# A change to a kernel

A Trainium2 kernel in raw Bass. Each change is traced through the code before it is run; then its result is given, and at the end why.

## The inputs

From the reference program:

~~~python
kernel_name = 'mk_adj_preln_d4_adj_r2_356be4'
~~~

The reference program's inputs, by name, type and shape:

~~~text
x: float32 [2048, 512]
adj: float32 [2048, 2048]
L0_gnn_W_seq: float32 [512, 512]
L0_gnn_a1: float32 [32]
L0_gnn_a2: float32 [32]
L0_gnn_W_out: float32 [512, 512]
L0_gnn_b_out: float32 [512]
L1_gnn_W: float32 [8, 512, 64]
L1_gnn_a1: float32 [8, 64]
L1_gnn_a2: float32 [8, 64]
L1_gnn_W1: float32 [256, 512]
L1_gnn_b1: float32 [256]
L1_gnn_W2: float32 [128, 256]
L1_gnn_b2: float32 [128]
L1_gnn_W3: float32 [256, 128]
L1_gnn_b3: float32 [256]
L1_gnn_W4: float32 [512, 256]
L1_gnn_b4: float32 [512]
L2_gnn_adj_scaling_factor: float32 []
L2_gnn_weight: float32 [512, 512]
L2_gnn_wgt_alpha: float32 []
L2_gnn_act_alpha: float32 []
L2_gnn_act_alpha2: float32 []
~~~

## The kernel

This version passes the check below. Parts that the changes do not touch are left out, as marked.

~~~python
from contextlib import ExitStack, contextmanager
import numpy as np
import concourse.bass as bass
from concourse import mybir
ALU = mybir.AluOpType
ACT = mybir.ActivationFunctionType
AXX = mybir.AxisListType.X
dt = mybir.dt
F32, F16, BF16, U8, I8, I32, FP8 = dt.float32, dt.float16, dt.bfloat16, dt.uint8, dt.int8, dt.int32, dt.float8e4
ds = bass.ds
P = 128
N, D = 2048, 512
NT = N // P
KT = D // P
CH = 4
NC = NT // CH
# ... lines 17 to 60 left out
def prepare(nc, k):
    H = k.heads[0]
    with ExitStack() as ctx:
# ... lines 64 to 68 left out
        av = sb("av0", [P, 2, D], F32)
        prod = [k.V[:, NT - KT * (j + 1):NT - KT * j, :] for j in range(2)]
# ... lines 71 to 78 left out
        x_in = [sem(f"x_in{c}") for c in range(NC)]
        consts, setup, cleared, wl_in, sc_in = (sem(f"s_{n}") for n in ("consts", "setup", "cleared", "wl_in", "sc_in"))
        ab_made, a_turned, a_taken, a8_made = (sem(f"s_{n}") for n in ("ab_made", "adj_turned", "adj_taken", "a8_made"))
        multiplied, folded = sem("s_multiplied"), sem("s_folded")
# ... lines 83 to 88 left out
        def _(sp):
            def tokens(c):
                sp.dma_start(k.X[:, CH * c:CH * c + CH, :], k.x[CW * c:CW * c + CW, :].rearrange("(t p) n -> p t n", p=P)).then_inc(x_in[c], 16)
            tokens(0)
            sp.dma_start(w[:], k.w[0].rearrange("(k p) n -> p k n", p=P)).then_inc(wl_in, 16)
            for j in range(2):
                sp.dma_start(av[:, j, :], k.a[0][j].unsqueeze(0).to_broadcast([P, D])).then_inc(wl_in, 16)
# ... lines 96 to 99 left out
            for i, ap in enumerate((k.s_adj, k.s_wgt, k.s_act, k.s_act2)):
                sp.dma_start(k.scal[:, i:i + 1], ap.unsqueeze(0).to_broadcast([P, 1])).then_inc(sc_in, 16)
            with sp.Fori(1, NC) as c:
                for s in range(CH):
                    sp.wait_ge(ab_made, 4 * c + (s - 3))
                    sp.wait_ge(a8_made, 4 * c + (s - 3))
                    sp.dma_start(stage[s][:], k.adj[ds(512 * c + 128 * s, P), :]).then_inc(adj_in[s], 16)
            sp.wait_ge(sc_in, 64)
        @block.gpsimd
        def _(pool):
# ... lines 110 to 117 left out
            pool.tensor_tensor(prod[1], w[:], av[:, 1, :].unsqueeze(1).to_broadcast([P, KT, D]), ALU.mult).then_inc(multiplied, 1)
# ... lines 119 to 127 left out
        def _(dve):
            def statistics(t):
                dve.wait_ge(x_in[t // CH], 16)
                dve.bn_stats(k.bn6[:, t, :], k.X[:, t, :]).then_inc(stats, 1)
# ... lines 132 to 155 left out
            dve.tensor_tensor(prod[0], w[:], av[:, 0, :].unsqueeze(1).to_broadcast([P, KT, D]), ALU.mult).then_inc(folded, 1)
# ... lines 157 to 159 left out
            fold(dve, k, 0, 0, prod[0]).then_inc(folded, 1)
            for_pe(0)
            dve.wait_ge(multiplied, 1)
            fold(dve, k, 0, 1, prod[1]).then_inc(folded, 1)
# ... lines 164 to 180 left out
            dve.tensor_scalar(k.ecol[:, NT:2 * NT], k.ecol[:, 0:NT], -1.0, 1.0, ALU.mult, ALU.add)
        @block.scalar
        def _(act):
# ... lines 184 to 188 left out
            def normed(t):
# ... lines 190 to 193 left out
                act.activation(h[t % 2][:], k.X[:, t, :], ACT.Relu, bias=k.nmr[:, t:t + 1], scale=k.rstd[:, t:t + 1]).then_inc(h_made, 1)
# ... lines 195 to 255 left out
def chunk_norm(dve, k, c, stats, stats_in, did, sd_made, scale=None):
# ... lines 257 to 259 left out
    for t in range(CH * c, CH * c + CH):
        last = dve.bn_aggr(k.mv[:, t, :], k.bn6[:, t, :])
    last.then_inc(stats_in, 1)
    dve.wait_ge(stats_in, c + 1)
    did(dve.tensor_scalar(k.rv[:, cs], k.mv[:, cs, 1], EPS, None, ALU.add))
# ... lines 265 to 270 left out
def fold(dve, k, i, j, prod):
    H = k.heads[i]
    for f in range(KT):
        last = dve.tensor_reduce(k.wab[:, i, f, 32 * j:32 * j + H], prod[:, f, :].rearrange("p (h d) -> p h d", h=H), AXX, ALU.add)
    return last
def ln_finish(k, act, dve, s_var, s_sd, did=None):
# ... lines 277 to 280 left out
    dve.tensor_scalar(k.rv[:], k.mv[:, :, 1], EPS, None, ALU.add).then_inc(s_var, 1)
# ... lines 282 to 285 left out
def newton(dve, did, r, v, tmp):
    did(dve.tensor_tensor(tmp, r, r, ALU.mult))
    did(dve.tensor_tensor(tmp, tmp, v, ALU.mult))
    did(dve.tensor_scalar(tmp, tmp, -0.5, 1.5, ALU.mult, ALU.add))
    did(dve.tensor_tensor(r, r, tmp, ALU.mult))
LN_STEPS = 6
def project(nc, k, i):
    H = k.heads[i]
    with ExitStack() as ctx:
        sb, pb, sem = scope(nc, ctx)
        w = k.w1
# ... lines 297 to 318 left out
        def _(sp):
            def both(c, s):
                sp.dma_start(S8[s][:], k.a8_dram[ds(CW * c + P * s, P), :]).then_inc(s8_in[s], 16)
                sp.dma_start(AT[s][:], k.at8_dram[:, ds(CH * c + s, 1), :].rearrange("p t n -> p (t n)")).then_inc(s8_in[s], 16)
            for s in range(CH):
                both(0, s)
            with sp.Fori(0, NC - 1) as c:
                for s in range(CH):
                    sp.wait_ge(s8_diag, 4 * c + (s + 1))
                    sp.dma_start(k.s8_dram[ds(CW * c + P * s, P), :], S8[s][:]).then_inc(s8_out[s], 16)
# ... lines 329 to 338 left out
        def _(act):
            v_taken.fill(act)
            def norm_to(t, b):
# ... lines 342 to 344 left out
                act.activation(h[b][:], k.X[:, ds(t, 1), :].rearrange("p t n -> p (t n)"), ACT.Relu,
                               bias=k.nmr[:, ds(t, 1)], scale=k.rstd[:, ds(t, 1)]).then_inc(h_ready, 1)
            def values(t, b):
                act.wait_ge(v_ready, t + 1)
                act.activation(k.V[:, ds(t, 1), :].rearrange("p t n -> p (t n)"), psV[b][:], ACT.Copy).then_inc(v_taken.sem, 1)
            def degrees(t, s):
# ... lines 351 to 357 left out
                act.activation(k.deg[:, ds(t, 1)], dsum[:], ACT.Copy).then_inc(deg_moved, 1)
# ... lines 359 to 372 left out
        def _(dve):
# ... lines 374 to 377 left out
            def symmetric(c, s):
                t = 4 * c + s
                a = S8[s][:].bitcast(FP8)
                b = S8[s][:, ds(t * P, P)].bitcast(FP8)
                dve.wait_ge(s8_in[s], 32 * c + 32)
                dve.tensor_tensor(a, a, AT[s][:].bitcast(FP8), ALU.add, saturate=False).then_inc(s8_sum, 1)
                dve.wait_ge(s8_sum, t + 1)
                dve.tensor_tensor(b, b, I4[:], ALU.add, saturate=False).then_inc(s8_diag, 1)
            def chunk(c, b):
# ... lines 387 to 397 left out
                dve.tensor_reduce(hs[:, ds(c, 1), :].rearrange("p c k -> p (c k)"), hT[b][:], AXX, ALU.add).then_inc(s_ms, 1)
                dve.wait_ge(r_ready, c + 1)
                dve.tensor_copy(k.arow[0:H, ds(CW * c, CW)], psR[b][0:H, :])
                dve.tensor_copy(k.brow[0:H, ds(CW * c, CW)], psR[b][32:32 + H, :]).then_inc(r_taken.sem, 1)
# ... lines 402 to 404 left out
            dve.tensor_tensor(hs[:, 0:2, :], hs[:, 0:2, :], hs[:, 2:4, :], ALU.add).then_inc(s_ms, 1)
            dve.wait_ge(s_ms, NC + 1)
            dve.tensor_tensor(hs[:, 0, :], hs[:, 0, :], hs[:, 1, :], ALU.add).then_inc(s_ms, 1)
# ... lines 408 to 444 left out
def factors(nc, k, i):
    H = k.heads[i]
    POOL_TILES = 5
    with ExitStack() as ctx:
# ... lines 449 to 455 left out
        if i == 0:
# ... lines 457 to 460 left out
            AT, E = k.AT8[:].bitcast(I32), empty[:].bitcast(I32).unsqueeze(1)
# ... lines 462 to 467 left out
        def _(dve):
# ... lines 469 to 482 left out
            did(dve.tensor_tensor(tb[:], psB[:], mxb[:].to_broadcast([P, NT, H]), ALU.subtract))
            did(dve.tensor_tensor(t0[:], psA[:], mxb[:].to_broadcast([P, NT, H]), ALU.add))
# ... lines 485 to 490 left out
            if i == 0:
# ... lines 492 to 497 left out
                dve.tensor_tensor(AT[:, 0:n], AT[:, 0:n], E.to_broadcast([P, n, N // 4]), ALU.bitwise_or)
        @block.gpsimd
        def _(pool):
            if i == 0:
# ... lines 502 to 504 left out
                pool.tensor_tensor(AT[:, NT - n:NT], AT[:, NT - n:NT], E.to_broadcast([P, n, N // 4]), ALU.add)
# ... lines 506 to 529 left out
def attend(nc, k, i):
# ... lines 531 to 540 left out
    with ExitStack() as ctx:
# ... lines 542 to 574 left out
        def _(sp):
            def load(n, j, head):
# ... lines 577 to 579 left out
                sp.dma_start(abc[u][:], k.a_dram[ds(head, 1), u * HW:(u + 1) * HW].to_broadcast([P, HW])).then_inc(a_in[u], 16)
# ... lines 581 to 586 left out
        def _(act):
# ... lines 588 to 598 left out
            def step(n, j, h, head):
                u = j % U
                for g in range(G):
                    if running(n):
# ... lines 603 to 607 left out
                        for jt in range(g * GT + on_dve[g], (g + 1) * GT):
                            last = act.activation(neg[u][:, jt, :].bitcast(I8), abc[u][:], ACT.Sign,
                                                  bias=k.bc[:, 0, jt, ds(head, 1)])
# ... lines 611 to 621 left out
        def _(dve):
# ... lines 623 to 629 left out
            def step(n, j, h, head):
# ... lines 631 to 645 left out
                if running(n):
                    for g in range(G + 2):
                        if g == 0:
                            dve.wait_ge(a_in[u], 16 * head + 16)
                        if g < G:
                            if started(n, U):
                                group_free(dve, n, g)
                            for jt in range(g * GT, g * GT + on_dve[g]):
                                last = dve.tensor_scalar(neg[u][:, jt, :], abc[u][:], k.bc[:, 1, jt, ds(head, 1)], EDGE,
# ... lines 655 to 666 left out
                if running(n, 2) and not k.merge_on_pool[i]:
                    out_ps.over(dve, G * (n - 2) + G - 1)
                    r = raw[u][:].rearrange("p t s l w -> p (t s) l w")
                    dve.scalar_tensor_tensor(r[:, :, 0, :], r[:, :, 1, :], 1.0 / LO, r[:, :, 0, :], ALU.mult,
                                             ALU.add).then_inc(merged, 1)
# ... lines 672 to 679 left out
        def _(pool):
            def scale(h):
                if started(h, 1):
                    pool.wait_ge(v_lo, h)
                for s in range(2):
                    col = k.cc[:, s, :, ds(h, 1)]
                    pool.tensor_tensor(vf[:, :, s, 0:DH], k.V[:, :, ds(h * DH, DH)], col.to_broadcast([P, NT, DH]), ALU.mult)
# ... lines 687 to 691 left out
            def step(n, j, h, head):
                u = j % U
                v = 1 - u
                if running(n, 3):
                    prev = head - 1 - v
                    r = raw[v]
                    if k.merge_on_pool[i]:
# ... lines 699 to 703 left out
                        pool.tensor_tensor(q[:, :, 0, :], q[:, :, 0, :], q[:, :, 1, :], ALU.add).then_inc(merged, 1)
                    pool.wait_ge(merged, n - 2)
                    for s in range(2):
                        last = pool.tensor_tensor(r[:, :, s, 0, :], r[:, :, s, 0, :],
                                                  k.rc[:, s, v * IT:(v + 1) * IT, ds(prev, 1)].to_broadcast([P, IT, W]), ALU.mult)
                    last.then_inc(scaled, 1)
                    pool.wait_ge(scaled, n - 2)
                    pool.tensor_tensor(tot[:], r[:, :, 0, 0, :], r[:, :, 1, 0, :], ALU.add).then_inc(summed, 1)
                if u == 1 and running(n) and h:
                    rest(head + 1, 1 - j // 2)
                for g in k.on_pool[i]:
                    if running(n):
# ... lines 716 to 718 left out
                        pool.tensor_tensor(pos[u][:].bitcast(I32)[:, q:q + GT],
                                           k.AT8[:].bitcast(I32)[:, sl, u * HW // 4:(u + 1) * HW // 4],
                                           neg[u][:].bitcast(I32)[:, sl], ALU.add).then_inc(pos_pool, 1)
                if running(n, 3):
                    pool.wait_ge(inverted, n - 2)
                    pool.tensor_tensor(k.V[:, v * IT:(v + 1) * IT, ds((head - 1 - v) * DH, DH)], tot[:, :, 0:DH],
                                       inv[:].to_broadcast([P, IT, DH]), ALU.mult).then_inc(stored, 1)
# ... lines 726 to 743 left out
                            g = c // GT
                            if t == 0 and c % GT == 0:
                                pe.wait_ge(cut, G * n + g + 1)
                                for done, groups in ((pos_dve, k.comp_dve[i]), (pos_pool, k.on_pool[i])):
                                    if g in groups:
                                        pe.wait_ge(done, len(groups) * n + groups.index(g) + 1)
                                passed(pe, pe_passed)
                            whole = g not in cg
                            if whole:
                                m = k.AT8[:, c, u * HW + t * P:u * HW + (t + 1) * P]
                            else:
                                m = pos[u][:, cg.index(g) * GT + c % GT, t * P:(t + 1) * P]
                            pe.matmul(ps[:, t, 0:2 * W], m.bitcast(FP8), pair[b][:, c, 0].rearrange("p l w -> p (l w)"),
                                      start=(c == 0), stop=(c == NT - 1), skip_group_check=True)
                            width = 2 if whole else 1
                            last = pe.matmul(ps[:, t, 2 * W * (2 - width):4 * W], neg[u][:, c, t * P:(t + 1) * P].bitcast(FP8),
                                             pair[b][:, c, S - width:S].rearrange("p s l w -> p (s l w)"),
                                             start=False, stop=(c == NT - 1), skip_group_check=True)
                            if t == IT - 1 and c % GT == GT - 1 and g < G - 1:
                                last.then_inc(group_used, 1)
                        if t % 2:
                            last.then_inc(rows_done, 1)
def run(eng, step, H):
    for n in range(4):
        step(n, n, True, n // 2)
    with every(eng, 2, H - 2, 2) as h0:
        for j in range(4):
            step(2 * h0 + j, j, True, h0 + j // 2)
    for n in range(2 * H - 4, 2 * H + 3):
        step(n, n % 4, n // 2 + 1 < H, n // 2)
def finish0(nc, k):
    with ExitStack() as ctx:
        sb, pb, sem = scope(nc, ctx)
        w = sb("wout", [P, KT, D], F32)
        bias = sb("bout", [P, D], F32)
        o = [sb(f"o0_{s}", [P, D], F32) for s in range(2)]
        oT = [sb(f"o0T_{s}", [P, KT, P], F32) for s in range(2)]
        z = [sb(f"z0_{s}", [P, D], F32) for s in range(2)]
        e = [sb(f"e0_{s}", [P, D], F32) for s in range(2)]
        psT = [pb(f"o_psT{s}", [P, KT, P]) for s in range(2)]
        psO = [pb(f"o_psO{s}", [P, D]) for s in range(2)]
        w_in, x_out = sem("o_w_in"), sem("o_x_out")
        x_in = [sem(f"o_x_in{c}") for c in range(NC)]
        o_copied, t_done, p_done, z_made, m_made, x_made, st_made = (
            sem(f"o_{n}") for n in ("copied", "turned", "product", "z", "m", "x", "stats"))
        r_made = sem("o_r")
        av = sb("av1", [P, 2, D], F32)
        prod = [sb(f"prod1_{j}", [P, KT, D], F32) for j in range(2)]
        w1_in, multiplied, stats_in, ln, sd_made = (sem(f"o_{n}") for n in ("w1_in", "multiplied", "stats_in", "ln", "sd"))
        wt = sb("wt", [P, KT, D], F32)
        sq = sb("wt_squares", [P, KT * D], BF16)
        st = sb("wstat", [P, 8], F32)
        psW = pb("w_ps", [P, 2])
        w2_in, wsum, wsq, wtot, wsteps, wroot = (sem(n) for n in ("w2_in", "w_sums", "w_squares", "w_totals", "w_steps", "w_root"))
        wflat = wt[:].rearrange("p k n -> p (k n)")
        oT_taken, e_taken = Ring(sem("o_T_taken"), 2), Ring(sem("o_e_taken"), 2)
        block = ctx.enter_context(nc.Block())
        @block.sync
        def _(sp):
            sp.dma_start(w[:], k.w_out.rearrange("(k p) n -> p k n", p=P)).then_inc(w_in, 16)
            sp.dma_start(bias[:], k.b_out.unsqueeze(0).to_broadcast([P, D])).then_inc(w_in, 16)
            for c in range(NC):
                sp.dma_start(k.X[:, CH * c:CH * c + CH, :], k.x[CW * c:CW * c + CW, :].rearrange("(t p) n -> p t n", p=P)).then_inc(x_in[c], 16)
            sp.dma_start(k.w1[:], k.w[1].rearrange("(k p) n -> p k n", p=P)).then_inc(w1_in, 16)
            for j in range(2):
                sp.dma_start(av[:, j, :], k.a[1][j].unsqueeze(0).to_broadcast([P, D])).then_inc(w1_in, 16)
            sp.dma_start(wt[:], k.w2.rearrange("(k p) n -> p k n", p=P)).then_inc(w2_in, 16)
            with sp.Fori(0, NC) as c:
                sp.wait_ge(x_made, 4 * c + 4)
                sp.dma_start(k.x1_dram[ds(CW * c, CW), :].rearrange("(t p) n -> p t n", p=P),
                             k.X[:, ds(4 * c, 4), :]).then_inc(x_out, 16)
            sp.wait_ge(x_out, 16 * NC)
        @block.gpsimd
        def _(pool):
            def tile(c, s, first):
                t = 4 * c + s
                if not (first and s < 2):
                    pool.wait_ge(t_done, t - 1)
                pool.tensor_copy(o[s % 2][:], k.V[:, ds(t, 1), :].rearrange("p t n -> p (t n)")).then_inc(o_copied, 1)
            for s in range(CH):
# ... lines 824 to 832 stand in the diff
        def _(pe):
            pe.wait_ge(w_in, 32)
            def turn(c, s):
                t = 4 * c + s
                pe.wait_ge(o_copied, t + 1)
                oT_taken.free(pe, t)
                for f in range(KT):
                    last = pe.transpose(psT[s % 2][:, f, :], o[s % 2][:, f * P:(f + 1) * P], k.ident[:])
                last.then_inc(t_done, 1)
            def product(c, s):
                t = 4 * c + s
                oT_taken.over(pe, t)
                z_free(pe, c, s)
                for f in range(KT):
                    last = pe.matmul(psO[s % 2][:], oT[s % 2][:, f, :], w[:, f, :], start=(f == 0), stop=(f == KT - 1))
                last.then_inc(p_done, 1)
            def z_free(pe, c, s):
                if 4 * c + s >= 2:
                    pe.wait_ge(z_made, 4 * c + (s - 1))
            def chunk(c):
                turn(c, 0)
                for s in range(CH):
                    if s + 1 < CH:
                        turn(c, s + 1)
                    product(c, s)
            for c in range(NC):
                chunk(c)
                if c in (0, 1):
                    pe.wait_ge(wsum if c == 0 else wsq, 1)
                    pe.matmul(psW[:, c:c + 1], k.ones[:], st[:, 2 * c:2 * c + 1], start=True, stop=True).then_inc(wtot, 1)
        @block.scalar
        def _(act):
            oT_taken.fill(act)
            e_taken.fill(act)
            def expo(t):
                s = t % CH
                act.wait_ge(m_made, t + 1)
                act.activation(e[s % 2][:], e[s % 2][:], ACT.Exp).then_inc(e_taken.sem, 1)
            def chunk(c, first):
                for s in range(CH):
                    t = 4 * c + s
                    act.wait_ge(t_done, t + 1)
                    if not (first and s < 2):
                        act.wait_ge(p_done, t - 1)
# ... lines 877 to 883 stand in the diff
                        act.activation(sq[:], wflat, ACT.Square, accum_out=st[:, 2:3]).then_inc(wsq, 1)
                    if (c, s) == (2, 2):
                        act.wait_ge(wsteps, 3)
                        act.activation(st[:, 4:5], st[:, 3:4], ACT.Sqrt).then_inc(wroot, 1)
            def root(c):
                cs = slice(CH * c, CH * c + CH)
                act.wait_ge(ln, CHUNK_LN * c + 1)
                act.activation(k.sd[:, cs], k.rv[:, cs], ACT.Sqrt).then_inc(sd_made, 1)
            for c in range(NC):
                chunk(c, c == 0)
            for t in range(NT - 2, NT):
                expo(t)
            root(NC - 1)
# ... lines 897 to 920 stand in the diff
            def weight_centred():
                dve.wait_ge(wtot, 1)
                quantise(dve.tensor_scalar(st[:, 1:2], psW[:, 0:1], 1.0 / (D * D), None, ALU.mult))
                quantise(dve.tensor_scalar(wflat, wflat, st[:, 1:2], None, ALU.subtract))
            def weight_variance():
                dve.wait_ge(wtot, 2)
                quantise(dve.tensor_scalar(st[:, 3:4], psW[:, 1:2], 1.0 / (D * D - 1), None, ALU.mult))
            def weight_scaled():
                dve.wait_ge(wroot, 1)
                quantise(dve.reciprocal(st[:, 5:6], st[:, 4:5]))
                quantise(dve.reciprocal(st[:, 6:7], k.scal[:, 1:2]))
                quantise(dve.tensor_scalar(wflat, wflat, st[:, 5:6], st[:, 6:7], ALU.mult, ALU.mult))
                quantise(dve.tensor_scalar(wflat, wflat, 1.0, -1.0, ALU.min, ALU.max))
            def weight_rounded():
                quantise(dve.tensor_scalar(wflat, wflat, 7.0, MAGIC, ALU.mult, ALU.add))
                quantise(dve.tensor_scalar(k.wq[:].rearrange("p k n -> p (k n)"), wflat, -MAGIC, None, ALU.add))
            weight = {(0, 1): weight_sum, (1, 0): weight_centred, (2, 0): weight_variance,
# ... lines 938 to 951 stand in the diff
    for t in range(NT):
        dve.bn_aggr(k.mv[:, t, :], k.bn6[:, t, :])
def finish1(nc, k):
    with ExitStack() as ctx:
        sb, pb, sem = scope(nc, ctx)
        w1 = sb("m_w1", [P, 4, 256], F32)
        w2 = sb("w2", [P, 2, P], F32)
        w3 = sb("w3", [P, 256], F32)
        w4 = sb("w4", [P, 2, D], F32)
        b1, b2, b3 = sb("b1", [P, 2], F32), sb("b2", [P, 1], F32), sb("b3", [P, 2], F32)
        b4 = sb("b4", [P, D], F32)
        st = [sb(f"m_st{s}", [P, D], F32) for s in range(2)]
        e = [sb(f"m_e{s}", [P, D], F32) for s in range(2)]
        en = [sb(f"m_en{s}", [P, D], F32) for s in range(2)]
        eT = [sb(f"m_eT{b}", [P, KT, CW], F32) for b in range(2)]
        o1 = sb("m_o1", [P, 2, CW], F32)
        o2 = sb("m_o2", [P, CW], F32)
        o3 = sb("m_o3", [P, 2, CW], F32)
        z = sb("m_z", [P, D], F32)
        psT = [pb(f"m_psT{s}", [P, KT, P]) for s in range(2)]
        psM = [pb(f"m_psM{s}", [P, CW]) for s in range(2)]
        psO = [pb(f"m_psO{s}", [P, D]) for s in range(CH)]
        w_in, x_in, st_made, x_made = sem("m_w_in"), sem("m_x_in"), sem("m_stats"), sem("m_x")
        steps, e_made, en_made, t_done = sem("m_steps"), sem("m_exp"), sem("m_enc"), sem("m_turned")
        layer, relu, p_done, z_made = sem("m_layer"), sem("m_relu"), sem("m_product"), sem("m_z")
        eT_made, at8_in = sem("m_eT_made"), sem("m_at8_in")
        block = ctx.enter_context(nc.Block())
        RELUS = 5
        STEPS = 3
        @block.sync
        def _(sp):
            for dst, src in ((w1[:], k.m_w1.rearrange("(k p) n -> p k n", p=P)), (w2[:], k.m_w2.rearrange("(k p) n -> p k n", p=P)),
                             (w3[:], k.m_w3), (w4[:], k.m_w4.rearrange("(k p) n -> p k n", p=P)), (b1[:], k.m_b1),
                             (b2[:], k.m_b2), (b3[:], k.m_b3), (b4[:], k.m_b4.unsqueeze(0).to_broadcast([P, D]))):
                sp.dma_start(dst, src).then_inc(w_in, 16)
            sp.dma_start(k.X[:], k.x1_dram[:].rearrange("(t p) n -> p t n", p=P)).then_inc(x_in, 16)
            sp.dma_start(k.AT8[:], k.at8_dram).then_inc(at8_in, 16)
            sp.wait_ge(at8_in, 16)
        @block.vector
        def _(dve):
            def exponent(t):
                did = Chain(dve, steps, STEPS * t)
                a, q = st[t % 2][:], e[t % 2][:]
                if t >= 2:
                    dve.wait_ge(en_made, t - 1)
                did(dve.tensor_scalar(a, k.V[:, t, :], k.ecol[:, NT + t:NT + t + 1], None, ALU.mult))
                did(dve.scalar_tensor_tensor(a, k.meanV[:], k.ecol[:, t:t + 1], a, ALU.mult, ALU.add))
                did(dve.tensor_scalar(q, a, 0.0, None, ALU.min))
            def encode(t):
                dve.wait_ge(e_made, t + 1)
                if t >= 2:
                    dve.wait_ge(t_done, t - 1)
                dve.scalar_tensor_tensor(en[t % 2][:], st[t % 2][:], 0.0, e[t % 2][:], ALU.max, ALU.add).then_inc(en_made, 1)
            def out(t):
                x = k.X[:, t, :]
                dve.wait_ge(p_done, t + 1)
                dve.tensor_tensor(z[:], psO[t % CH][:], b4[:], ALU.add).then_inc(z_made, 1)
                dve.wait_ge(z_made, t + 1)
                dve.tensor_tensor(x, x, z[:], ALU.add).then_inc(x_made, 1)
                dve.wait_ge(x_made, t + 1)
                dve.bn_stats(k.bn6[:, t, :], x).then_inc(st_made, 1)
            for c in range(NC + 2):
                if c == 2:
                    dve.wait_ge(w_in, 128)
                    dve.wait_ge(x_in, 16)
                for s in range(CH + 1):
                    t = CH * c + s
                    if c < NC and s < CH:
                        exponent(t)
                    if c < NC and s:
                        encode(t - 1)
                    if c >= 2 and s:
                        out(t - 1 - 2 * CH)
            aggregate(dve, k, st_made)
        @block.scalar
        def _(act):
            def expo(t):
                act.wait_ge(steps, STEPS * (t + 1))
                act.activation(e[t % 2][:], e[t % 2][:], ACT.Exp).then_inc(e_made, 1)
            def turned(t):
                s = t % CH
                act.wait_ge(t_done, t + 1)
                act.activation(eT[t // CH % 2][:, :, s * P:(s + 1) * P], psT[s % 2][:], ACT.Copy, bias=-1.0).then_inc(eT_made, 1)
            def relus(c, rs):
                for r in rs:
                    dst, bias = ((o1[:, 0, :], b1[:, 0:1]), (o1[:, 1, :], b1[:, 1:2]), (o2[:], b2[:]),
                                 (o3[:, 0, :], b3[:, 0:1]), (o3[:, 1, :], b3[:, 1:2]))[r]
                    act.wait_ge(layer, RELUS * c + r + 1)
                    act.activation(dst, psM[(r + 1) % 2][:] if r > 1 else psM[r][:], ACT.Relu, bias=bias).then_inc(relu, 1)
# ... lines 1041 to 1058 left out
        def _(pe):
# ... lines 1060 to 1071 left out
            for c in range(NC):
# ... lines 1073 to 1075 left out
                for r in range(2):
                    for f in range(4):
                        last = pe.matmul(psM[r][:], w1[:, f, r * P:(r + 1) * P], eT[c % 2][:, f, :], start=(f == 0), stop=(f == 3))
# ... lines 1079 to 1090 left out
                for s in range(CH):
                    t = CH * c + s
                    if c:
                        pe.wait_ge(z_made, t - 3)
                    for f in range(2):
                        last = pe.matmul(psO[s][:], o3[:, f, s * P:(s + 1) * P], w4[:, f, :], start=(f == 0), stop=(f == 1))
                    last.then_inc(p_done, 1)
                turn(CH * c + CH + 3)
def support(nc, k):
    AHEAD = 2
    with ExitStack() as ctx:
# ... lines 1102 to 1123 left out
        def _(dve):
# ... lines 1125 to 1135 left out
            def integer(t, s):
# ... lines 1137 to 1139 left out
                dve.tensor_scalar(xq[s][:], h[s][:], -MAGIC, None, ALU.add).then_inc(x_ready, 1)
            def quantise(t, s):
# ... lines 1142 to 1145 left out
                did(dve.tensor_scalar(a, a, 15.0, MAGIC, ALU.mult, ALU.add))
                dve.tensor_scalar(k.Q[:, ds(t, 1), :].rearrange("p t n -> p (t n)"), a, -MAGIC, None, ALU.add).then_inc(q_made, 1)
# ... lines 1148 to 1161 left out
        def _(pool):
            def chunk(c):
                for s in range(CH):
# ... lines 1165 to 1167 left out
                    pool.tensor_scalar(h[s][:], h[s][:], 15.0, MAGIC, ALU.mult, ALU.add).then_inc(h_rounded, 1)
            chunks(pool, chunk)
        @block.scalar
        def _(act):
            ln_finish(k, act, None, s_var, s_sd)
            act.wait_ge(s_ln, LN_STEPS)
            def norm(t, s):
# ... lines 1175 to 1177 left out
                act.activation(h[s][:], k.X[:, ds(t, 1), :].rearrange("p t n -> p (t n)"), ACT.Relu,
                               bias=k.nmr[:, ds(t, 1)], scale=k.rstd[:, ds(t, 1)]).then_inc(h_ready, 1)
# ... lines 1180 to 1226 left out
def propagate(nc, k):
    with ExitStack() as ctx:
# ... lines 1229 to 1238 left out
        names = ("deg_steps", "col", "prod", "stats", "ln", "sd", "z", "zhi", "zlo", "taken")
        deg_steps, c_made, p_done, stats, ln, sd_made, z_made, z_hi, z_lo, taken = (sem(f"l_{n}") for n in names)
# ... lines 1241 to 1244 left out
        def _(sp):
            for q in range(4):
                sp.dma_start(S8[:, 4 * q:4 * q + 4, :], k.s8_dram[q * CW:(q + 1) * CW, :].rearrange("(t p) n -> p t n", p=P)).then_inc(a_in[q], 16)
            with sp.Fori(0, NT) as t:
                sp.wait_ge(taken, 2 * NT + t + 1)
                sp.dma_start(k.out[ds(P * t, P), :], k.X[:, ds(t, 1), :].rearrange("p t n -> p (t n)")).then_inc(s_out, 16)
            sp.wait_ge(s_out, 16 * NT)
        def flat(x, t):
            return x[:, ds(t, 1)].rearrange("p t n -> p (t n)")
        @block.gpsimd
        def _(pool):
            def columns(r, t, s, src, first):
                if not (first and s < 2):
                    pool.wait_ge(p_done, NT * r + t - 1)
                pool.tensor_copy(col[s % 2][:].bitcast(I32), src[:].bitcast(I32)[:, :, ds(t * 32, 32)]).then_inc(c_made, 1)
# ... lines 1260 to 1297 left out
        def _(act):
            act.wait_ge(deg_steps, 2)
            act.activation(dt_[:], dinv[:], ACT.Sqrt).then_inc(root, 1)
            for c in range(NC):
# ... lines 1302 to 1305 left out
                for s in range(CH):
# ... lines 1307 to 1309 left out
                    act.activation(zf[s][:], k.X[:, t, :], ACT.Relu, bias=k.nmr[:, t:t + 1], scale=k.rstd[:, t:t + 1]).then_inc(z_made, 1)
                    act.activation(Z[:, t, 0, :], k.X[:, t, :], ACT.Relu, bias=k.nmr[:, t:t + 1], scale=k.rstd[:, t:t + 1]).then_inc(z_hi, 1)
            with every(act, 0, NT, 2) as t:
                for s in range(2):
                    act.wait_ge(taken, NT + t + (s + 1))
                    act.activation(Y[:, ds(t + s, 1), 0, :].rearrange("p t n -> p (t n)"), zf[s][:], ACT.Copy).then_inc(z_hi, 1)
        @block.vector
        def _(dve):
# ... lines 1318 to 1330 left out
            def residual(t):
                dve.wait_ge(p_done, t + 1)
                dve.scalar_tensor_tensor(k.X[:, t, :], ps[:, t % 8, :], k.scal[:, 7:8], k.X[:, t, :], ALU.mult, ALU.add).then_inc(taken, 1)
                dve.wait_ge(taken, t + 1)
                dve.bn_stats(k.bn6[:, t, :], k.X[:, t, :]).then_inc(stats, 1)
            def norm(c):
                chunk_norm(dve, k, c, stats, stats_in, Chain(dve, ln, LNS * c), sd_made, dm[:, CH * c:CH * c + CH])
            def low(c):
                for t in range(CH * c, CH * c + CH):
                    dve.wait_ge(z_made, t + 1)
# ... lines 1341 to 1349 left out
            with every(dve, 0, NT, 2) as t:
                for s in range(2):
                    dve.wait_ge(p_done, NT + t + (s + 1))
                    dve.tensor_scalar(zf[s][:], ps[:, 4 * s, :], fac[:, ds(t + s, 1)], None, ALU.mult).then_inc(taken, 1)
                    dve.wait_ge(z_hi, NT + t + (s + 1))
                    dve.tensor_tensor(Y[:, ds(t + s, 1), 1, :].rearrange("p t n -> p (t n)"), zf[s][:],
                                      Y[:, ds(t + s, 1), 0, :].rearrange("p t n -> p (t n)"), ALU.subtract).then_inc(z_lo, 1)
            with every(dve, 0, NT, 2) as t:
                for s in range(2):
                    x = flat(k.X, t + s)
                    dve.wait_ge(p_done, 2 * NT + t + (s + 1))
                    dve.scalar_tensor_tensor(x, ps[:, 4 * s, :], 0.5 / YS, x, ALU.mult, ALU.add).then_inc(taken, 1)
# ... lines 1362 to 1365 left out
def program(nc, args, out):
# ... lines 1367 to 1387 left out
    with ExitStack() as ctx:
# ... lines 1389 to 1398 left out
        k.bn6 = sb("bn6", [P, NT, 6], F32)
# ... lines 1400 to 1406 left out
        for i in range(2):
            with ExitStack() as rows:
                sr = scope(nc, rows)[0]
                k.X = sr(f"X_{i}", [P, NT, D], F32)
# ... lines 1411 to 1413 left out
                else:
                    with ExitStack() as weight:
                        k.w1 = scope(nc, weight)[0]("w1", [P, KT, D], F32)
# ... lines 1417 to 1421 left out
        k.X = sb("X_2", [P, NT, D], F32)
# ... lines 1423 to 1451 left out
~~~

## The check

Each version is built for the chip and then run in the instruction-level simulator with its race detector on. The run must end, and the outputs must be finite and agree with the reference within bounds. A version can fail by a data race, a semaphore race, a deadlock, NaN or inf, wrong values, a read of memory that it has not written, or a refusal by the build. The simulator fills memory that was never written with NaN and refuses most reads of bytes that still belong to an earlier tile.

## Change 1, to the kernel above

~~~diff
--- before.py
+++ after.py
@@ -824,9 +824,10 @@
                 tile(0, s, True)
             pool.wait_ge(w1_in, 48)
             for j in range(2):
-                pool.tensor_tensor(prod[j][:], k.w1[:], av[:, j, :].unsqueeze(1).to_broadcast([P, KT, D]), ALU.mult).then_inc(multiplied, 1)
                 for s in range(CH):
                     tile(j + 1, s, False)
+                    last = pool.tensor_tensor(prod[j][:, s, :], k.w1[:, s, :], av[:, j, :], ALU.mult)
+                last.then_inc(multiplied, 1)
             for s in range(CH):
                 tile(3, s, False)
         @block.tensor
@@ -877,7 +878,7 @@
                     act.activation(oT[s % 2][:], psT[s % 2][:], ACT.Copy).then_inc(oT_taken.sem, 1)
                     if t >= 2:
                         expo(t - 2)
-                    if c and s == 3:
+                    if c and s == 2:
                         root(c - 1)
                     if (c, s) == (1, 3):
                         act.wait_ge(wsteps, 2)
@@ -897,24 +898,27 @@
         @block.vector
         def _(dve):
             dve.wait_ge(w_in, 32)
-            def tile(c, s, first):
-                t = 4 * c + s
-                x = k.X[:, ds(t, 1), :].rearrange("p t n -> p (t n)")
+            def exponent(t):
+                b = t % 2
                 dve.wait_ge(p_done, t + 1)
-                dve.tensor_tensor(z[s % 2][:], psO[s % 2][:], bias[:], ALU.add).then_inc(z_made, 1)
+                if t >= 2:
+                    dve.wait_ge(x_made, t - 1)
+                dve.tensor_tensor(z[b][:], psO[b][:], bias[:], ALU.add).then_inc(z_made, 1)
                 dve.wait_ge(z_made, t + 1)
-                dve.tensor_scalar(e[s % 2][:], z[s % 2][:], 0.0, None, ALU.min).then_inc(m_made, 1)
+                dve.tensor_scalar(e[b][:], z[b][:], 0.0, None, ALU.min).then_inc(m_made, 1)
+            def tile(t):
+                b = t % 2
                 e_taken.over(dve, t)
-                dve.scalar_tensor_tensor(z[s % 2][:], z[s % 2][:], 0.0, e[s % 2][:], ALU.max, ALU.add).then_inc(r_made, 1)
+                dve.scalar_tensor_tensor(z[b][:], z[b][:], 0.0, e[b][:], ALU.max, ALU.add).then_inc(r_made, 1)
                 dve.wait_ge(r_made, t + 1)
-                if s == 0:
-                    dve.wait_ge(x_in[c], 16)
-                dve.scalar_tensor_tensor(x, z[s % 2][:], -1.0, x, ALU.add, ALU.add).then_inc(x_made, 1)
+                dve.wait_ge(x_in[t // CH], 16)
+                dve.scalar_tensor_tensor(k.X[:, t, :], z[b][:], -1.0, k.X[:, t, :], ALU.add, ALU.add).then_inc(x_made, 1)
                 dve.wait_ge(x_made, t + 1)
-                dve.bn_stats(k.bn6[:, ds(t, 1), :].rearrange("p t n -> p (t n)"), x).then_inc(st_made, 1)
+                dve.bn_stats(k.bn6[:, t, :], k.X[:, t, :]).then_inc(st_made, 1)
             def norm(c):
                 chunk_norm(dve, k, c, st_made, stats_in, Chain(dve, ln, CHUNK_LN * c), sd_made)
             quantise = Chain(dve, wsteps)
+            exponent(0)
             def weight_sum():
                 dve.wait_ge(w2_in, 16)
                 dve.tensor_reduce(st[:, 0:1], wflat, AXX, ALU.add).then_inc(wsum, 1)
@@ -938,14 +942,16 @@
                       (2, 3): weight_scaled, (3, 0): weight_rounded}
             for c in range(NC):
                 for s in range(CH):
-                    tile(c, s, c == 0)
-                    if c and s == 1:
+                    if CH * c + s + 1 < NT:
+                        exponent(CH * c + s + 1)
+                    tile(CH * c + s)
+                    if c and s == 0:
                         norm(c - 1)
                     if (c, s) in weight:
                         weight[c, s]()
-                if c < 2:
-                    dve.wait_ge(multiplied, c + 1)
-                    fold(dve, k, 1, c, prod[c])
+                if c >= 2:
+                    dve.wait_ge(multiplied, c - 1)
+                    fold(dve, k, 1, c - 2, prod[c - 2])
             norm(NC - 1)
 def aggregate(dve, k, st_made):
     dve.wait_ge(st_made, NT)
~~~

### Trace

1. The hunks, in diff order.
   - Pool: one 3-D product per j becomes four slices `prod[j][:, s, :]`, each after `tile(j + 1, s, False)`. One `multiplied` increment follows the fourth.
   - ScalarE: `root(c - 1)` moves from s == 3 to s == 2 (`ln`, `sd_made`, `k.rv`, `k.sd`).
   - VectorE: the old `tile` splits into `exponent(t)` (psO, z, e; `p_done`, `x_made`, `z_made`, `m_made`) and `tile(t)` (e, z, `k.X`, bn6; `e_taken`, `r_made`, `x_in`, `x_made`, `st_made`). `exponent(0)` is a prologue.
   - VectorE loop: `exponent(t + 1)` runs before `tile(t)`, norm moves from s == 1 to s == 0, and the folds move from c = 0, 1 to c = 2, 3.

2. Pool shapes. s runs over CH = 4 and the middle dimension is KT = 512 // 128 = 4, so s = 0..3 covers all of prod[j]. `k.w1[:, s, :]` and `av[:, j, :]` are both [128, 512] fp32 in SBUF, which is legal on Pool. `pool.wait_ge(w1_in, 48)` still stands ahead and covers the three loads of 16.

3. Does the single increment cover slices 0 to 2? The Trainium skill's GPSIMD page says each core starts N+1 only after its own share of N, and that completion needs all eight cores. Every slice spans the same partitions per core, so the fourth slice's completion implies every core finished the first three. `multiplied` reaches 1 after slice (0,3) and 2 after (1,3). The interleaved copies touch only o and V. Covered.

4. Fold counts. At c = 2 the wait is `multiplied` >= 1, then fold of prod[0]; at c = 3 it is >= 2, then prod[1]. Both prods exist only under these names, and Pool writes each whole before its increment. Pool reaches 1 after copying tile 7 and 2 after tile 11. Those copies wait for `t_done` >= 6 and 10, reached long before VectorE ends chunks 2 and 3. No fold is lost: j = 0 and j = 1 both run.

5. z and e reuse. `exponent(2)` writes z[0] after `x_made` >= 1, the final z read of `tile(0)`. `exponent(9)` needs `x_made` >= 8, given by `tile(7)`; `exponent(15)` needs 14, given by `tile(13)`. In every case `tile(t - 2)` precedes `exponent(t)` in program order, so the wait can be met. e[b] was last read by the ALU.max instruction of `tile(t - 2)`, whose `r_made` was waited before the x_made instruction. The in-place Exp on it ended before `e_taken.over(dve, t - 2)`. Both buffers are free.

6. Reads after writes inside the halves. The min waits `z_made` >= t + 1. `expo(t)` waits `m_made` >= t + 1. `tile(t)` passes `e_taken.over(dve, t)`, so e holds Exp, and z was waited through `z_made`. The addition waits `r_made` >= t + 1, and bn_stats waits `x_made` >= t + 1. `exponent(t + 1)` uses the opposite parity. The Ring body is left out; the same index t is passed, and e_taken has one fill, with a Ring depth of 2, and one increment per tile.

7. PSUM. `product(t)` for t >= 2 waits `z_made` >= t - 1, which `exponent(t - 2)` raises after its read of psO[t % 2]. For t = 2 that is 1; for t = 15 it is 14. Each [128, 512] fp32 psO fills one 2 KiB bank, so the read of one and the matmul into the other do not collide. `exponent(t)` itself waits `p_done` >= t + 1. Ordered.

8. Does the lookahead lock the engines? Take t = 0: before `tile(0)`, `exponent(1)` needs product(1). That needs oT copy 1, which ScalarE issues without any VectorE result. PE runs turn(2) before product(1), and of the oT copies that needs only copy 0. `tile(0)` then needs expo(0), issued after copy 2, which needs turn(2) and `p_done` >= 1. Mid-loop, t = 6: `exponent(7)` needs product(7), hence `z_made` >= 6, from `exponent(5)`. ScalarE before copy 7 has expo(4), whose m exists. No cycle there.

9. Chunk edges carry extra PE waits. After chunk 0 PE needs `wsum`, raised at (0, 1) after `tile(1)`. `tile(1)` needs expo(1), after copy 3, after turn(3) and product(1), all in chunk 0. `exponent(4)`, which does need chunk 1, comes at (0, 3), later. After chunk 1 PE needs `wsq`: ScalarE at (1, 3) waits `wsteps` >= 2 from weight_centred at (1, 0). There VectorE needs product(5), expo(4), the load behind `x_in[1]`, norm(0) and `wtot` >= 1. `exponent(8)` waits at (1, 3), past weight_centred. Both edges open.

10. Does the moved root meet the moved norm? At (c, 0) VectorE runs `exponent(4c + 1)`, `tile(4c)`, then `norm(c - 1)`. ScalarE at (c, 2) runs copy 4c + 2, expo(4c), then root(c - 1). `tile(4c)` needs expo(4c), which stands before the root; copy 4c + 2 needs `t_done` >= 4c + 3 and `p_done` >= 4c + 1, both independent of norm. The root waits `ln` >= CHUNK_LN * (c - 1) + 1, raised inside norm before its sd use. For c = 1, 2, 3 this pairs roots 0, 1, 2; root 3 and norm(3) follow their loops. With s == 2 the root precedes the Sqrt of (2, 2), whose `wsteps` >= 3 comes from weight_variance, after norm(1). That is again the producer's order. Lines 257 to 259 and 265 to 270 are left out; the norm's tiles are still all issued by then.

11. Weight state. The Square reads wflat after `wsteps` >= 2, and VectorE next writes wflat at (2, 3) after `wroot` >= 1, which follows the Square through `wsq`, `wtot` and `wsteps`. The second psW matmul waits `wsq`, which follows VectorE's read of column 0. So no bank conflict on psW.

12. X and the tail. `x_in[t // CH]` is waited for every tile, with one load of 16 each. SP stores chunk c after `x_made` >= 4c + 4, still one increment per tile; bn_stats only reads X beside it. The guard `CH * c + s + 1 < NT` stops at exponent 15, so 16 exponents and 16 tiles run. ScalarE ends with expo(14), expo(15) and root(3); the m values of both tiles precede `tile(14)` and `tile(15)`.

13. Weighing. No printed line yields a race, a cycle or a changed value. The riskiest access is the early write of z[b] and e[b] in `exponent(t + 1)` ahead of `tile(t)`. It is closed by `dve.wait_ge(x_made, t - 1)` inside `exponent`, together with `tile`'s `r_made` and `e_taken` waits. The riskiest schedule point, norm at s == 0, is matched by root at s == 2. The version is expected to pass; the remaining doubt is in the helper lines left out.

Verdict before the run: it passes the check (chance of passing: 93 in 100).

### Result

The version passed the check.

## Why change 1 passed

A near version deadlocked:

~~~text
DeadlockException: Deadlock detected!
simulate(): machine quiescent with 14 timeline(s) still parked — deadlock:
  Core 0: DVE waits for ACT, ACT waits for DVE.
  The program has branches, so an instruction said to be still to come may never run.
  Core 0: DVE is stuck at I-4417 (Reciprocal, kernel.py:266): o_sd (Sem185) is 1 and must be >= 2. ACT I-4237 (Activation, kernel.py:892) would add 1, but comes 6 instructions after I-4230, where ACT is stuck; 2 more instructions would add to it.
  Core 0: ACT is stuck at I-4230 (Activation, kernel.py:888): w_steps (Sem19
~~~

From that version to this one:

~~~diff
--- before.py
+++ after.py
@@ -879,5 +879,5 @@
                     if t >= 2:
                         expo(t - 2)
-                    if c and s == 3:
+                    if c and s == 2:
                         root(c - 1)
                     if (c, s) == (1, 3):
~~~

The easiest place to break was the meeting of `norm(c - 1)` on VectorE with `root(c - 1)` on ScalarE. At (2, 0) VectorE runs `norm(1)`, which needs the second `sd_made` increment, and only then `weight_variance`, the step that raises `wsteps` to 3. At (2, 2) ScalarE waits `act.wait_ge(wsteps, 3)` for `act.activation(st[:, 4:5], st[:, 3:4], ACT.Sqrt)`.

The line `if c and s == 2:` stands above that block, so `root(1)` is issued first. It raises `sd_made` to 2, `norm(1)` ends, `weight_variance` runs and the Sqrt is released.

The near version has `if c and s == 3:`. There ScalarE reaches the `wsteps` wait at (2, 2) with `root(1)` still ahead in its queue. The message fits: DVE is stuck on `o_sd`, which is 1 and must be at least 2; ACT I-4237, which would add 1, comes 6 instructions after I-4230, where ACT is stuck on `w_steps`. The message is cut off before the needed count; from the code it is likely 3.

The deciding rule comes from the code and the message: a queue issues in program order, so a producer placed behind a wait on its own consumer never runs. The early z and e writes are separately held by `dve.wait_ge(x_made, t - 1)`. The new order on the chip is not run.

The trace in hindsight. Step 10 decided it: it placed root(1) before the Sqrt of (2, 2) and tied `wsteps` >= 3 to `weight_variance` after `norm(1)`. It did not say outright that s == 3 would deadlock. Step 6 rested on the left-out Ring body for `e_taken`, and step 10 on the left-out lines of `chunk_norm`; the pass settles in the simulator that neither hides a stop or a race. The message also shows that the left-out part of `chunk_norm` waits on `o_sd` before its Reciprocal.

To carry over. When a normalisation step moves earlier on one engine, check every wait on the partner engine that stands before the matching root, and whether its increment comes only after that normalisation.
